# A change to a kernel

A Trainium2 kernel in raw Bass. Each change is traced through the code before it is run; then its result is given, and at the end why.

## The inputs

From the reference program:

~~~python
kernel_name = 'mk_vit_tower_d2_tok_img1024_r4_640e9c'
~~~

The reference program's inputs, by name, type and shape:

~~~text
x: float32 [64, 3, 128, 128]
L0_tok_W1: float32 [768, 256]
L0_tok_b1: float32 [256]
L0_tok_W2: float32 [256, 256]
L0_tok_b2: float32 [256]
L0_attn_Wq: float32 [256, 1024]
L0_attn_Wk: float32 [256, 1024]
L0_attn_Wv: float32 [256, 1024]
L0_attn_Wo: float32 [1024, 256]
L0_ffn_sh_gate: float32 [256, 128]
L0_ffn_sh_up: float32 [256, 128]
L0_ffn_sh_down: float32 [128, 256]
L0_ffn_r_gate: float32 [7, 256, 128]
L0_ffn_r_up: float32 [7, 256, 128]
L0_ffn_r_down: float32 [7, 128, 256]
L0_ffn_w_r: float32 [256, 7]
L0_ffn_b_r: float32 [7]
L0_ffn_routing_bias: float32 [7]
L1_attn_wq: float32 [256, 64]
L1_attn_bq: float32 [64]
L1_attn_wqc: float32 [64, 128]
L1_attn_bqc: float32 [128]
L1_attn_wqr: float32 [256, 128]
L1_attn_bqr: float32 [128]
L1_attn_wkv: float32 [256, 64]
L1_attn_bkv: float32 [64]
L1_attn_wkr: float32 [256, 128]
L1_attn_bkr: float32 [128]
L1_attn_wkc: float32 [64, 128]
L1_attn_bkc: float32 [128]
L1_attn_wv: float32 [64, 256]
L1_attn_bv: float32 [256]
L1_attn_wo: float32 [256, 256]
L1_attn_bo: float32 [256]
L1_ffn_router_weight: float32 [16, 256]
L1_ffn_router_bias: float32 [16]
L1_ffn_w_gate: float32 [16, 128, 256]
L1_ffn_w_up: float32 [16, 128, 256]
L1_ffn_w_down: float32 [16, 256, 128]
~~~

## The kernel

This version passes the check below. Parts that the changes do not touch are left out, as marked.

~~~python
import math
from dataclasses import dataclass
from contextlib import ExitStack
import numpy as np
import concourse.bass as bass
from concourse import mybir
F32 = mybir.dt.float32
F32R = mybir.dt.float32r
BF16 = mybir.dt.bfloat16
ALU = mybir.AluOpType
ACT = mybir.ActivationFunctionType
AX = mybir.AxisListType
P = 128
D = 256
KD = D // P
IMAGES = 64
SEQ = 64
TOKENS = IMAGES * SEQ
TILE = 512
# ... lines 20 to 22 left out
IMG_T = TILE // SEQ
# ... lines 24 to 27 left out
HEADS = 16
PAIRS = HEADS // 2
# ... lines 30 to 61 left out
SORTED = (BY_GROUP, BY_EXPERT, BY_EXPERT, BY_GROUP)
# ... lines 63 to 89 left out
def product3(eng, out, lhs, rhs, start=True, stop=True, skip=False):
    terms = ((0, 0), (0, 1), (1, 0))
    for n, (a, b) in enumerate(terms):
        mm = eng.matmul(out, lhs[a], rhs[b], start=start and n == 0, stop=stop and n == len(terms) - 1, skip_group_check=skip)
    return mm
def both_values(nc, two, most):
    _, values = nc.values_load_multi_w_load_instructions(two, engines=(mybir.EngineType.PE,), min_val=0, max_val=most)
    return values
class Core:
    def __init__(self, nc, ctx, dram):
# ... lines 100 to 108 left out
        self.mask = sb(ctx, "mask", [P, SEQ])
# ... lines 110 to 117 left out
    def sb(self, ctx, name, shape, dt=F32):
        return ctx.enter_context(self.nc.sbuf_tensor(name, shape, dt))
    def ps(self, ctx, name, shape):
        return ctx.enter_context(self.nc.psum_tensor(name, shape, F32))
    def sem(self, name):
        if self.early is None:
            return self.ctx.enter_context(self.nc.semaphore(name))
# ... lines 125 to 130 left out
def patch_phase(core, stages, w_qk):
    nc, d = core.nc, core.dram
    with ExitStack() as ctx:
# ... lines 134 to 138 left out
        b1, b2, earlier = sb("b1", [P, KD]), sb("b2", [P, D]), sb("earlier", [P, P])
# ... lines 140 to 210 left out
        def _(dve):
# ... lines 212 to 242 left out
            dve.tensor_copy(core.mask_bf[:].rearrange("p (i k) -> p i k", k=SEQ),
                            core.mask[:].rearrange("p (i k) -> p i k", i=1).broadcast_to([P, IMG_T, SEQ]))
# ... lines 245 to 284 left out
class Norm:
# ... lines 286 to 288 left out
        self.core = core
# ... lines 290 to 300 left out
    def invert(self, dve, blocks):
        cols = slice(*blocks)
        self.inversions += 1
        dve.wait_ge(self.root_done, self.inversions)
        dve.reciprocal(self.core.rstd[:, cols], self.core.var_eps[:, cols]).then_inc(self.inverted, 1)
# ... lines 306 to 335 left out
class Late:
    results: object
    rows: int
# ... lines 339 to 365 left out
        at = step - stage
        i = at if at < self.first_move else at - PAUSE0
        return [i] if 0 <= i < len(self.order) and self.at(i) == at else []
def shared_phase(core, experts, width, top_k, chunks, moves, combine_step, next_w, row_of, weight):
# ... lines 370 to 378 left out
    LOADS, STORES = 4, 2
    with ExitStack() as ctx:
# ... lines 381 to 540 left out
        def _(dve):
# ... lines 542 to 566 left out
            def add_shared(i):
                n, h = own_block(i), i
                dve.wait_ge(down, h + 1)
                rows = core.h[:, n:n + 2, :]
                dve.tensor_tensor(rows, rows, p_y[h % 2][:].rearrange("p (b n) -> p b n", n=D), ALU.add).then_inc(y_added, 1)
# ... lines 572 to 713 left out
        def _(pe):
# ... lines 715 to 720 left out
            def turn_pair(i):
                if plan.is_own[i]:
                    if plan.owns[i] >= CH // 2:
                        pe.wait_ge(xn_done, plan.owns[i] - CH // 2 + 1)
                    rows = [own_rows(own_block(i) + b) for b in range(2)]
                else:
                    x = plan.moves[i]
                    pe.wait_ge(loaded[x % LOADS], 16 * (x // LOADS + 1))
                    rows = [moved[x % LOADS][:, b, :] for b in range(2)]
                if i >= 2:
                    pe.wait_ge(xt_lo, i - 1)
                for k in range(KD):
                    for b in range(2):
                        last = pe.transpose(p_xt[i % 2][:, (2 * k + b) * P:(2 * k + b + 1) * P], rows[b][:, k * P:(k + 1) * P], core.ident[:])
# ... lines 735 to 783 left out
            def count_rows(c):
                chosen = slice(0, width * counts[c])
# ... lines 786 to 829 left out
        self.before = [sum(unit is not None for unit in self.units[:u]) for u in range(len(self.units))]
# ... lines 831 to 841 left out
def sorted_phase(core, experts, chunks, sorting, moves, combine_step, out):
# ... lines 843 to 858 left out
    LOADS, STORES = 4, 2
    with ExitStack() as ctx:
# ... lines 861 to 919 left out
        def _(sp):
# ... lines 921 to 924 left out
            def load(x):
# ... lines 926 to 931 left out
                sp.dma_start(moved[x % LOADS][:, :, 0:sorting[c].width()], d["rows"][c][2 * P * j:2 * P * (j + 1)].rearrange("(b p) n -> p b n", p=P))\
# ... lines 933 to 959 left out
        def _(pool):
# ... lines 961 to 972 left out
            def scatter(c):
                pool.wait_ge(routed, c + 1)
                for n in range(*chunks[c]):
                    for k in range(sorting[c].k):
                        pool.indirect_dma_start(out=d["rows"][c][0:rooms[c] * P],
# ... lines 978 to 1046 left out
        def _(dve):
# ... lines 1048 to 1091 left out
            def routing(c):
# ... lines 1093 to 1117 left out
                pairs = [(slice(0, GROUPS - far), slice(far, GROUPS), pick[far]) for far in range(1, GROUPS)]
# ... lines 1119 to 1222 left out
            def combine(g):
# ... lines 1224 to 1226 left out
                rows = core.h[:, first:first + by.entry, :]
                for k in range(by.k):
                    if k > 0:
                        dve.wait_ge(halfway, rounds[g] + k)
                    if by.members > 1:
                        last = dve.tensor_tensor(rows, rows, got[:, 2 * k:2 * k + 2, :], ALU.add)
                    else:
                        last = dve.scalar_tensor_tensor(rows[:, 0, :], got[:, k, :], weight[:, first, k:k + 1], rows[:, 0, :], ALU.mult, ALU.add)
# ... lines 1235 to 1277 left out
        def _(pe):
# ... lines 1279 to 1285 left out
            def turn_pair(i):
                if flow.is_own[i]:
                    if flow.owns[i] >= CH // 2:
                        pe.wait_ge(xn_done, flow.owns[i] - CH // 2 + 1)
                    rows = [own_rows(own_block(i) + b) for b in range(2)]
                else:
                    x = flow.moves[i]
                    pe.wait_ge(loaded[x % LOADS], 16 * (x // LOADS + 1))
                    rows = [moved[x % LOADS][:, b, :] for b in range(2)]
                if i >= 2:
                    pe.wait_ge(xt_lo, i - 1)
                for k in range(KD):
                    for b in range(2):
                        last = pe.transpose(p_xt[i % 2][:, (2 * k + b) * P:(2 * k + b + 1) * P], rows[b][:, k * P:(k + 1) * P], core.ident[:])
# ... lines 1300 to 1349 left out
            def count_rows(c):
                chosen = slice(0, sorting[c].lists * counts[c])
# ... lines 1352 to 1365 left out
                if flow.hidden(s - 1):
                    turn_hidden(s - 1)
                if flow.hidden(s - 2):
                    down_product(s - 2)
                for c in range(len(chunks)):
                    if s == flow.last_unit[flow.last_own[c]] + (0 if burst[c] > chosen_in[c] else chosen_in[c] + 1):
                        count_rows(c)
class Banks:
    def __init__(self, full, free, order, base=(0, 0), absent=()):
        self.full, self.free, self.order, self.base, self.absent = full, free, order, base, absent
    def before(self, t, place):
        bank = self.order[place]
        same = lambda places: sum(self.order[n] == bank for n in places)
        if is_first(t):
            return self.base[bank] + same(n for n in range(place) if n not in self.absent)
        return t * same(range(len(self.order))) + self.base[bank] + same(range(place)) - same(self.absent)
    def wait_free(self, eng, t, place):
        at_least(eng, self.free[self.order[place]], self.before(t, place))
    def wait_full(self, eng, t, place):
        eng.wait_ge(self.full[self.order[place]], self.before(t, place) + 1)
    def wait_read(self, eng, t, place):
        eng.wait_ge(self.free[self.order[place]], self.before(t, place) + 1)
def row_groups(a):
    return a[:].rearrange("p j i k -> p (j i) k")
def per_row(a):
    return a[:].rearrange("p (r k) -> p r k", k=1).broadcast_to([P, 2 * PAIRS, SEQ])
def flat3(a):
    return a[:].rearrange("p a n -> p (a n)")
PIECE = 1024
def split_pieces(pool, w_in, w, src, pieces, here, done):
    for n in range(pieces):
        if n >= 2:
            pool.wait_ge(done, 2 * n - 2)
        pool.dma_start(w_in[n % 2][:], src[n]).then_inc(here[n % 2], 16)
        if n >= 1:
            split_piece(pool, w_in, w, n - 1, here, done)
    split_piece(pool, w_in, w, pieces - 1, here, done)
def split_piece(pool, w_in, w, n, here, done):
    cols = slice(n * PIECE, (n + 1) * PIECE)
    pool.wait_ge(here[n % 2], 16 * (n // 2) + 16)
    pool.tensor_copy(w[0][:, cols], w_in[n % 2][:]).then_inc(done, 1)
    pool.wait_ge(done, 2 * n + 1)
    pool.tensor_tensor(w[1][:, cols], w_in[n % 2][:], w[0][:, cols].bitcast(F32), ALU.subtract).then_inc(done, 1)
def attention0_phase(core, w_in, w_qk):
    nc, d = core.nc, core.dram
    nb = HB0
    with ExitStack() as ctx:
        sb = lambda n, shape, dt=F32: core.sb(ctx, "a0_" + n, shape, dt)
        sem = lambda n: core.sem("a0_" + n)
        w_vo = [sb("w_hi", [P, 4 * PIECE], F32R), sb("w_lo", [P, 4 * PIECE], F32R)]
        xn = sb("xn", [P, CH, D])
        xt = [sb("xt_hi", [P, KD, TILE], F32R), sb("xt_lo", [P, KD, TILE], F32R)]
        qt, kt, v = sb("qt", [P, nb, TILE]), sb("kt", [P, nb, TILE]), sb("v", [P, CH, QKV0])
        s = [sb(f"s{i}", [P, PAIRS, 2, SEQ]) for i in range(CH)]
        mx, totals = sb("mx", [P, 2 * PAIRS]), [sb(f"total{i}", [P, 2 * PAIRS]) for i in range(CH)]
        pt = sb("pt", [P, PAIRS, P])
        ot = [sb("ot_hi", [P, nb, 2, SEQ], F32R), sb("ot_lo", [P, nb, 2, SEQ], F32R)]
        st = sb("st", [P, CH, DVE_BN])
        e_lo, zero = sb("e_lo", [P, WCOLS], F32R), sb("zero", [P, ROW])
        e_in, e_hi = w_in[0][:, 0:WCOLS], w_in[1][:, 0:WCOLS].bitcast(F32R)
        wr_in = [sb(f"wr_in{i}", [P, KD, n]) for i, n in enumerate((E0, E1))]
        p_s, p_t, p_o, p_j = (core.ps(ctx, "a0_" + n, [P, 2, TILE]) for n in ("S", "T", "O", "J"))
        norm = core.norm
        e_free, e_here, e_split, e_stored, filled, zeroed, r_here, r_hi = (
            sem(n) for n in ("e_free", "e_here", "e_split", "e_stored", "filled", "zeroed", "r_here", "r_hi"))
        blank = [(rows, first, min(first + 8, rows.shape[0] // P)) for rows in d["rows0"] + d["rows"] for first in range(0, rows.shape[0] // P, 8)]
        w_here, w_split = [sem("w_here0"), sem("w_here1")], sem("w_split")
        xn_done, turned, xt_hi, xt_lo, residual = (sem(n) for n in ("xn_done", "turned", "xt_hi_done", "xt_lo_done", "residual"))
        s_mm, masked, max_done, s_out, exp_done, soft, p_done = (sem(n) for n in ("s_mm", "masked", "max", "s_out", "exp", "soft", "p_done"))
        t_mm, pt_out, o_mm, ot_hi, ot_lo, added, stats = (
            sem(n) for n in ("t_mm", "pt_out", "o_mm", "ot_hi_done", "ot_lo_done", "added", "stats"))
        Q = [0, 2, 5, 7, 10, 12, 15, 17]
        K = [n + 1 for n in Q]
        W = [4, 9, 14, 20]
        V = [19] + list(range(21, 28))
        j = Banks([sem("j_full0"), sem("j_full1")], [sem("j_free0"), sem("j_free1")],
                  [n % 2 for n in range(28)], absent=W)
        def tail_before(c):
            bank = j.order[W[c]]
            return j.before(TILES, j.order.index(bank)) + sum(j.order[place] == bank for place in W[:c])
# ... lines 1446 to 1451 stand in the diff
            sp.wait_ge(e_free, 1)
            for e in range(SPLIT_EXPERTS):
                if e > 0:
                    sp.wait_ge(e_split, 2 * e)
                sp.dma_start(e_in, d["we"][e]).then_inc(e_here, 16)
                for part, have in ((0, e_hi), (1, e_lo[:])):
                    sp.wait_ge(e_split, 2 * e + 1 + part)
                    sp.dma_start(d["we_parts"][part, e], have.bitcast(F32)).then_inc(e_stored, 16)
                for rows, first, end in blank[e * len(blank) // SPLIT_EXPERTS:(e + 1) * len(blank) // SPLIT_EXPERTS]:
                    width = rows.shape[1]
                    sp.dma_start(rows[first * P:end * P].rearrange("(b p) n -> p b n", p=P),
                                 zero[:, 0:width].rearrange("p (b n) -> p b n", b=1).broadcast_to([P, end - first, width])).then_inc(filled, 16)
            sp.wait_ge(e_stored, 32 * SPLIT_EXPERTS)
            sp.wait_ge(filled, 16 * len(blank))
        @block.gpsimd
        def _(pool):
            pool.memset(zero[:], 0.0).then_inc(zeroed, 1)
            split_pieces(pool, w_in, w_vo, d["wa0"][4:8], 4, w_here, w_split)
            pool.wait_ge(zeroed, 1)
            pool.wait_ge(w_split, 8)
            pool.nop(nofuse=True).then_inc(e_free, 1)
            def split_expert(e):
                hold(pool, e_here, 16 * e + 16)
                if not is_first(e):
                    hold(pool, e_stored, 32 * e)
                pool.tensor_copy(e_hi, e_in).then_inc(e_split, 1)
                hold(pool, e_split, 2 * e + 1)
                pool.tensor_tensor(e_lo[:], e_in, e_hi.bitcast(F32), ALU.subtract).then_inc(e_split, 1)
            first = core.h[:, 0:CH, :]
            pool.tensor_tensor(first, first, core.xn0[:, :, 0:D], ALU.add).then_inc(residual, 1)
            pool.wait_ge(r_here, 96)
            for i in range(2):
                pool.tensor_copy(core.wr[i][0][:], wr_in[i][:]).then_inc(r_hi, 1)
            pool.wait_ge(r_hi, 2)
            for i in range(2):
                pool.tensor_tensor(core.wr[i][1][:], wr_in[i][:], core.wr[i][0][:].bitcast(F32), ALU.subtract)
            per_tile = SPLIT_EXPERTS // TILES
            for e in range(per_tile):
                split_expert(e)
            with pool.Fori(1, TILES) as t:
                hold(pool, xn_done, t)
                rows = core.h[:, bass.ds(CH * t, CH), :]
                pool.tensor_tensor(rows, rows, xn[:], ALU.add).then_inc(residual, 1)
                for e in range(per_tile):
                    split_expert(per_tile * t + e)
        @block.scalar
        def _(act):
            for i in range(2):
                act.dma_start(wr_in[i][:], d[f"wr{i}"]).then_inc(r_here, 16)
                for n in range(2):
                    act.dma_start(core.bias[i][n][:], d[f"rb{i}"][n].partition_broadcast(P)).then_inc(r_here, 16)
            def projected(t, place, out):
                j.wait_full(act, t, place)
                bank = j.order[place]
                act.copy(out, p_j[:, bank, :]).then_inc(j.free[bank], 1)
            def exp(g, c):
                act.wait_ge(s_out, g + 1)
                act.activation(s[c][:], s[c][:], ACT.Exp, scale=1.0 / math.sqrt(DK0)).then_inc(exp_done, 1)
            def turned_out(g):
                act.wait_ge(t_mm, g + 1)
                act.copy(flat3(pt), flat3(p_t)).then_inc(pt_out, 1)
            def output_high(g):
                act.wait_ge(o_mm, g + 1)
                act.copy(ot[0][:], p_o[:].rearrange("p i (j q) -> p j i q", q=SEQ)).then_inc(ot_hi, 1)
            def body(t, last=False):
                act.wait_ge(turned, t + 1)
                act.copy(flat3(xt[0]), flat3(p_o)).then_inc(xt_hi, 1)
                for b in range(nb):
                    if not is_first(t):
                        (turned_out, output_high)[b % 2](CH * (t - 1) + b // 2)
                    projected(t, Q[b], qt[:, b, :])
                    projected(t, K[b], kt[:, b, :])
                    if b == 1 and not is_first(t):
                        exp(CH * t - 1, CH - 1)
                    if b == 4 and is_first(t):
                        norm.root(act, norm.LATE)
                for c in range(CH):
                    for half in range(2):
                        projected(t, V[2 * c + half], v[:, c, half * TILE:(half + 1) * TILE])
                    if c < CH - 1:
# ... lines 1532 to 1541 left out
        def _(dve):
            def shift(g, c):
                scores = p_s[:].rearrange("p a (r k) -> p (a r) k", k=SEQ)
                masks = core.mask[:].rearrange("p (r k) -> p r k", r=1).broadcast_to([P, 2 * PAIRS, SEQ])
# ... lines 1546 to 1559 left out
            def output_low(g):
                dve.wait_ge(ot_hi, g + 1)
                dve.tensor_tensor(ot[1][:], p_o[:].rearrange("p i (j q) -> p j i q", q=SEQ), ot[0][:].bitcast(F32), ALU.subtract)\
# ... lines 1563 to 1569 left out
                row = core.h[:, bass.ds(CH * (t - 1) + c, 1), :].rearrange("p a n -> p (a n)")
                dve.tensor_tensor(row, row, p_j[:, bank, 0:D], ALU.add).then_inc(j.free[bank], 1)
            def statistics(t):
                row_statistics(dve, core, st, stats, t, CH * t, CH)
            def body(t, last=False):
                dve.wait_ge(xt_hi, t + 1)
                dve.tensor_tensor(flat3(xt[1]), flat3(p_o), flat3(xt[0]).bitcast(F32), ALU.subtract).then_inc(xt_lo, 1)
                if is_first(t):
                    norm.last_tiles(dve, st)
                else:
                    shift(CH * t - 1, 3)
                    softmax(CH * t - 3, 1)
                    output_low(CH * (t - 1))
                    softmax(CH * t - 2, 2)
                    dve.wait_ge(residual, t)
                    add(t, 0)
                    output_low(CH * (t - 1) + 1)
                    softmax(CH * t - 1, 3)
                if not last:
                    hold(dve, residual, t + 1)
                    normalise(dve, core, xn, t + 1).then_inc(xn_done, 1)
                if is_first(t):
                    norm.invert(dve, norm.LATE)
                if not is_first(t):
                    add(t, 1)
                    output_low(CH * (t - 1) + 2)
                    add(t, 2)
                    output_low(CH * (t - 1) + 3)
                g = CH * t
                shift(g, 0)
                if not is_first(t):
                    add(t, 3)
                shift(g + 1, 1)
                softmax(g, 0)
                shift(g + 2, 2)
                if not is_first(t) and not last:
                    bank = j.order[W[3]]
                    hold(dve, j.free[bank], j.before(t, W[3]) + 1)
                    statistics(t - 1)
            looped(dve, TILES, body)
            dve.wait_ge(stats, 3 * (TILES - 2))
            norm.request(dve, norm.EARLY)
            shift(CH * TILES - 1, 3)
            softmax(CH * TILES - 3, 1)
            dve.wait_ge(residual, TILES)
            for c in range(CH):
                output_low(CH * (TILES - 1) + c)
                if c == 0:
                    softmax(CH * TILES - 2, 2)
                    softmax(CH * TILES - 1, 3)
                if c == 1:
                    norm.first_rows(dve)
                if c == 2:
                    bank = j.order[W[3]]
                    dve.wait_ge(j.free[bank], j.before(TILES - 1, W[3]) + 1)
                    statistics(TILES - 2)
                add(TILES, c, tail=True)
        @block.tensor
        def _(pe):
            def queries_keys(t, b):
                for which, place in enumerate((Q[b], K[b])):
                    bank = j.order[place]
                    j.wait_free(pe, t, place)
                    for k in range(KD):
                        at = at_qk(b, which, k)
                        mm = product3(pe, p_j[:, bank, :], [part[:, at:at + P] for part in w_qk], [part[:, k, :] for part in xt],
                                      start=k == 0, stop=k == KD - 1)
                    mm.then_inc(j.full[bank], 1)
            def values_in(t, n):
                c, half = n // 2, n % 2
                bank = j.order[V[n]]
                j.wait_free(pe, t, V[n])
                for k in range(KD):
                    at = at_v(k, half)
                    mm = product3(pe, p_j[:, bank, :], [part[:, k, c * P:(c + 1) * P] for part in xt],
                                  [part[:, at:at + TILE] for part in w_vo], start=k == 0, stop=k == KD - 1)
                mm.then_inc(j.full[bank], 1)
            def scores(t, g, c):
                if c == 0:
                    j.wait_read(pe, t, Q[-1])
                    j.wait_read(pe, t, K[-1])
# ... lines 1651 to 1663 stand in the diff
                for b in range(PAIRS):
                    mm = pe.transpose(p_t[:, b // 4, (b % 4) * P:(b % 4 + 1) * P],
                                      s[c][:, b].rearrange("p i k -> p (i k)"), core.ident[:])
                mm.then_inc(t_mm, 1)
            def values(t, g, c):
                if c == 0:
                    j.wait_read(pe, t, V[-2])
                    j.wait_read(pe, t, V[-1])
                hold(pe, pt_out, g + 1)
                for b in range(PAIRS):
                    for img in range(2):
                        for head in range(2):
# ... lines 1676 to 1682 stand in the diff
                pe.wait_ge(ot_lo, CH * (t - 1) + c + 1)
                if tail:
                    pe.wait_ge(j.free[bank], tail_before(c))
                else:
                    j.wait_free(pe, t, W[c])
                for b in range(nb):
                    mm = product3(pe, p_j[:, bank, 0:D], [part[:, b].rearrange("p i q -> p (i q)") for part in ot],
                                  [part[:, at_o(b):at_o(b) + D] for part in w_vo], start=b == 0, stop=b == nb - 1)
                mm.then_inc(j.full[bank], 1)
            def body(t, last=False):
                g0 = CH * (t - 1)
                at_least(pe, xn_done, t)
                turn(pe, core, p_o, core.xn0 if is_first(t) else xn).then_inc(turned, 1)
                if not is_first(t):
                    scores(t - 1, g0 + CH - 1, CH - 1)
                    turn_probabilities(g0, 0)
                pe.wait_ge(xt_lo, t + 1)
                for b in range(nb):
                    queries_keys(t, b)
                    if not is_first(t):
                        c = b // 2
                        if b % 2 == 0:
                            values(t - 1, g0 + c, c)
                        elif c < CH - 1:
                            output(t, c)
                            turn_probabilities(g0 + c + 1, c + 1)
                g = CH * t
                if is_first(t):
                    pe.wait_ge(w_split, 8)
                values_in(t, 0)
                scores(t, g, 0)
                if not is_first(t):
                    output(t, CH - 1)
                for c in range(CH):
                    if c > 0:
                        values_in(t, 2 * c)
                    values_in(t, 2 * c + 1)
                    if c < CH - 2:
                        scores(t, g + c + 1, c + 1)
            looped(pe, TILES, body)
            scores(TILES - 1, CH * TILES - 1, CH - 1)
            turn_probabilities(CH * (TILES - 1), 0)
            for c in range(CH):
                g = CH * (TILES - 1) + c
                values(TILES - 1, g, c)
                if c < CH - 1:
                    turn_probabilities(g + 1, c + 1)
                output(TILES, c, tail=True)
def attention1_phase(core, w, late):
    nc, d = core.nc, core.dram
    with ExitStack() as ctx:
        sb = lambda n, shape, dt=F32: core.sb(ctx, "a1_" + n, shape, dt)
        sem = lambda n: core.sem("a1_" + n)
        xn = sb("xn", [P, CH, D])
        xt = [sb("xt_hi", [P, KD, TILE], F32R), sb("xt_lo", [P, KD, TILE], F32R)]
        comp = sb("comp", [P, TILE])
        comps = [sb("comp_hi", [P, IMG_T, 2, SEQ], F32R), sb("comp_lo", [P, IMG_T, 2, SEQ], F32R)]
        comp_twice = comp[:].rearrange("p (i a n) -> p i a n", a=1, n=SEQ).broadcast_to([P, IMG_T, 2, SEQ])
        rope = [sb(f"rope{i}", [P, TILE]) for i in range(4)]
        qt = [sb(f"qt{i}", [P, KD, TILE]) for i in range(2)]
        kz = [sb(f"kz{i}", [P, KD, IMG_T, 2, SEQ]) for i in range(2)]
        vz = [sb(f"vz{i}", [P, IMG_T, PAIRS, 2 * DK1]) for i in range(2)]
        s = [sb(f"s{i}", [P, PAIRS, 2, SEQ]) for i in range(CH)]
        mx, totals = sb("mx", [P, 2 * PAIRS]), [sb(f"total{i}", [P, 2 * PAIRS]) for i in range(CH)]
        pt = sb("pt", [P, PAIRS, P])
        ot = [sb("ot_hi", [P, KD, P], F32R), sb("ot_lo", [P, KD, P], F32R)]
        st = sb("st", [P, CH, DVE_BN])
        cos, sin, head_mask = sb("cos", [P, SEQ]), sb("sin", [P, SEQ]), sb("head_mask", [P, 2])
        bias = sb("bias", [P, 9])
        kc_bias = sb("kc_bias", [P, 2])
        bo = sb("bo", [P, D])
        late_rows = sb("late_rows", [P, late.chunk[1] - late.chunk[0], late.k, D])
        p_s, p_t, p_j = (core.ps(ctx, "a1_" + n, [P, 2, TILE]) for n in ("S", "T", "J"))
        p_o, p_w = (core.ps(ctx, "a1_" + n, [P, TILE]) for n in ("O", "W"))
        norm = core.norm
        c_in, zeros, kc_ready = sem("c_in"), sem("zeros"), sem("kc_bias_done")
        late_in, late_half, late_added = sem("late_in"), sem("late_half"), sem("late_added")
        xn_done, turned, xt_hi, xt_lo, residual = (sem(n) for n in ("xn_done", "turned", "xt_hi_done", "xt_lo_done", "residual"))
        comp_hi, comp_lo, rope_sum, roped = (sem(n) for n in ("comp_hi_done", "comp_lo_done", "rope_sum", "roped"))
        row_tile, max_done, s_out, exp_done, summed, inverse, p_done = (
# ... lines 1763 to 1775 left out
        def _(pool):
# ... lines 1777 to 1780 left out
            def add_bias(t):
                if not is_first(t):
                    hold(pool, xn_done, t)
                rows = core.h[:, bass.ds(CH * t, CH), :]
                pool.tensor_tensor(rows, rows, bo[:].rearrange("p (c n) -> p c n", c=1).broadcast_to([P, CH, D]), ALU.add)\
# ... lines 1786 to 1793 left out
            def late_gather(n):
                for k in range(late.k):
                    pool.indirect_dma_start(out=late_rows[:, n - late.chunk[0], k, :], out_offset=None, in_=late.results,
                                            in_offset=bass.IndirectOffsetOnAxis(ap=late.row_of[:, n, k:k + 1], axis=0),
                                            bounds_check=late.rows - 1, oob_is_err=False).then_inc(late_in, 16)
# ... lines 1799 to 1830 left out
        def _(act):
# ... lines 1832 to 1843 left out
            def queries_keys(n, u):
                by_image = lambda a: a.rearrange("p (i n) -> p i n", n=SEQ)
                act.wait_ge(rope_sum, 2 * n + 2)
                act.activation(qt[u][:, 1, :], rope[0][:], ACT.Gelu)
                for head in range(2):
                    done = act.activation(kz[u][:, 1, :, head, :], by_image(rope[2][:]), ACT.Gelu, scale=head_mask[:, head:head + 1])
                done.then_inc(roped, 1)
                j.wait_full(act, n, QC)
                act.activation(qt[u][:, 0, :], p_j[:, 1, :], ACT.Gelu, bias=bias[:, 5:6]).then_inc(j.free[1], 1)
                j.wait_full(act, n, KC)
                for head in range(2):
                    done = act.activation(kz[u][:, 0, :, head, :], by_image(p_j[:, 0, :]), ACT.Gelu,
                                          scale=head_mask[:, head:head + 1], bias=kc_bias[:, head:head + 1])
                done.then_inc(j.free[0], 1)
            def values_out(n, u):
                for i, place in enumerate(V):
                    bank = j.order[place]
                    j.wait_full(act, n, place)
                    for head in range(2):
                        rows, cols = slice(SEQ * head, SEQ * (head + 1)), slice(head * DK1, (head + 1) * DK1)
                        done = act.copy(vz[u][rows, 2 * i:2 * i + 2, :, cols],
                                        p_j[rows, bank, :].rearrange("p (i j f) -> p i j f", i=2, f=2 * DK1)[:, :, :, cols])
# ... lines 1866 to 1869 left out
            def turned_out(g):
                act.wait_ge(t_mm, g + 1)
                act.copy(flat3(pt), flat3(p_t)).then_inc(pt_out, 1)
# ... lines 1873 to 1919 left out
        def _(dve):
# ... lines 1921 to 1927 left out
            def rotate(n, i):
# ... lines 1929 to 1932 left out
                dve.scalar_tensor_tensor(rope[i][:].rearrange("p (i n) -> p i n", n=SEQ),
                                         p_j[:, bank, :].rearrange("p (i n) -> p i n", n=SEQ), bias[:, 1 + i:2 + i],
                                         table[:].rearrange("p (i n) -> p i n", i=1).broadcast_to([P, IMG_T, SEQ]),
                                         ALU.add, ALU.mult).then_inc(j.free[bank], 1)
            def shift(g, c):
                scores = p_s[:].rearrange("p a (r k) -> p (a r) k", k=SEQ)
# ... lines 1939 to 2033 left out
        def _(pe):
# ... lines 2035 to 2040 left out
            def from_rows(n, i):
# ... lines 2042 to 2046 left out
                for k in range(KD):
                    mm = product3(pe, p_j[:, bank, :], weights(at_x(i, k), P), [part[:, k, :] for part in xt],
                                  start=k == 0, stop=k == KD - 1)
                mm.then_inc(j.full[bank], 1)
# ... lines 2051 to 2056 left out
            def values_in(n):
                for half, place in enumerate(V):
                    bank = j.order[place]
                    j.wait_free(pe, n, place)
                    for i in range(2):
                        twice = [part[:, 2 * half + i].rearrange("p a n -> p (a n)") for part in comps]
                        mm = product3(pe, p_j[:, bank, i * D:(i + 1) * D], twice, weights(at_v, D))
                    mm.then_inc(j.full[bank], 1)
            def scores(n, u, g, c):
# ... lines 2066 to 2069 left out
                for bank in range(2):
                    pe.matmul(p_s[:, bank, :], core.ident_bf[:], core.mask_bf[:], start=True, stop=False, skip_group_check=True)
                for q in range(4):
                    rows, bank = slice(32 * q, 32 * q + 32), q % 2
                    if q >= 2:
                        pe.wait_ge(row_tile, 4 * g + q - 1)
                    for b in range(KD):
                        for i in range(2):
                            img, at = 2 * c + i, (scored(b, q) % 4) * P
                            mm = pe.matmul(p_s[SEQ * i:SEQ * (i + 1), bank, at:at + P], qt[u][rows, b, img * SEQ:(img + 1) * SEQ],
                                           kz[u][rows, b, img].rearrange("p a k -> p (a k)"), start=False, stop=True, skip_group_check=True)
                    mm.then_inc(row_tile, 1)
            def turn_probabilities(g, c):
                pe.wait_ge(p_done, g + 1)
                for b in range(PAIRS):
                    mm = pe.transpose(p_t[:, b // 4, (b % 4) * P:(b % 4 + 1) * P],
                                      s[c][:, b].rearrange("p i k -> p (i k)"), core.ident[:])
                mm.then_inc(t_mm, 1)
            def values(t, u, g, c):
# ... lines 2089 to 2092 left out
                for b in range(KD):
                    for i in range(2):
                        for q in range(4):
                            mm = pe.matmul(p_o[32 * q:32 * q + 32, b * P + i * SEQ:b * P + (i + 1) * SEQ],
                                           vz[u][:, 2 * c + i, 4 * b + q, :], pt[:, scored(b, q), i * SEQ:(i + 1) * SEQ],
                                           start=True, stop=True)
                mm.then_inc(o_mm, 1)
            def output(g):
                at_least(pe, added, g)
                pe.wait_ge(ot_lo, g + 1)
                for b in range(KD):
                    mm = product3(pe, p_w[:, 0:D], [part[:, b] for part in ot],
                                  weights(at_o(b), D), start=b == 0, stop=b == KD - 1)
                mm.then_inc(w_mm, 1)
# ... lines 2107 to 2161 left out
def swap_halves(w):
    half = w.shape[-1] // 2
    return np.concatenate([w[..., half:], w[..., :half]], axis=-1)
def rope_tables():
    inv = (1.0 / np.float32(10000.0) ** (np.arange(0, P, 2, dtype=np.float32) / np.float32(P))).astype(np.float32)
    freqs = np.arange(SEQ, dtype=np.float32)[:, None] * inv[None, :]
# ... lines 2168 to 2195 left out
        core = Core(nc, ctx, dram)
# ... lines 2197 to 2212 left out
def kernel(**inputs):
# ... lines 2214 to 2239 left out
    at = np.arange(SEQ)
# ... lines 2241 to 2243 left out
    dram = {k[3:]: nc.dram_tensor(k, v.shape, F32, kind="ExternalInput").ap() for k, v in arrays.items()}
    dram["we_parts"] = nc.dram_tensor("we_parts", (2, SPLIT_EXPERTS, P, WCOLS), F32).ap()
    rooms = [most_blocks((high - low) * P, 2, E0 - 1) * P for low, high in CHUNKS0]
    dram["rows0"] = [nc.dram_tensor(f"rows0_{c}", (rows, D), F32).ap() for c, rows in enumerate(rooms)]
    dram["results0"] = [nc.dram_tensor(f"results0_{c}", (rows, D), F32).ap() for c, rows in enumerate(rooms)]
    rooms = [by.rooms(chunk) * P for by, chunk in zip(SORTED, CHUNKS)]
    dram["rows"] = [nc.dram_tensor(f"rows{c}", (rows, SORTED[c].width()), F32).ap() for c, rows in enumerate(rooms)]
    dram["results"] = [nc.dram_tensor(f"results{c}", (rows, D), F32).ap() for c, rows in enumerate(rooms)]
# ... lines 2252 to 2254 left out
    return r.results[0]["out_h"].reshape(IMAGES, SEQ, D)
~~~

## The check

Each version is built for the chip and then run in the instruction-level simulator with its race detector on. The run must end, and the outputs must be finite and agree with the reference within bounds. A version can fail by a data race, a semaphore race, a deadlock, NaN or inf, wrong values, a read of memory that it has not written, or a refusal by the build. The simulator fills memory that was never written with NaN and refuses most reads of bytes that still belong to an earlier tile.

## Change 1, to the kernel above

~~~diff
--- before.py
+++ after.py
@@ -1446,6 +1446,7 @@
         at_qk = lambda b, which, k: ((b * 2 + which) * KD + k) * P
         at_v = lambda k, half: k * QKV0 + half * TILE
         at_o = lambda b: 2 * PIECE + b * D
+        half_of = lambda b, head: (b + head) % 2
         block = ctx.enter_context(nc.Block())
         @block.sync
         def _(sp):
@@ -1651,13 +1652,16 @@
                 if not is_first(g):
                     hold(pe, masked, g)
                 for turn_of in range(2):
-                    for n in range(8):
-                        for bank in range(2):
-                            head = (bank + turn_of) % 2
-                            b, img = 4 * bank + n // 2, 2 * c + n % 2
-                            rows, cols = slice(64 * head, 64 * head + 64), slice(img * SEQ, (img + 1) * SEQ)
-                            mm = pe.matmul(p_s[rows, bank, n * SEQ:(n + 1) * SEQ], qt[rows, b, cols], kt[rows, b, cols],
-                                           start=True, stop=True)
+                    for two in range(2):
+                        for i in range(2):
+                            img = 2 * c + i
+                            for bank in range(2):
+                                head = (bank + turn_of) % 2
+                                rows, cols = slice(64 * head, 64 * head + 64), slice(img * SEQ, (img + 1) * SEQ)
+                                for b in (4 * bank + 2 * two, 4 * bank + 2 * two + 1):
+                                    half, n = half_of(b, head), 2 * (b % 4) + i
+                                    mm = pe.matmul(p_s[64 * half:64 * half + 64, bank, n * SEQ:(n + 1) * SEQ], qt[rows, b, cols], kt[rows, b, cols],
+                                                   start=True, stop=True)
                 mm.then_inc(s_mm, 1)
             def turn_probabilities(g, c):
                 pe.wait_ge(p_done, g + 1)
@@ -1676,7 +1680,7 @@
                             rows = slice(64 * img, 64 * img + 64)
                             mm = pe.matmul(p_o[64 * head:64 * head + 64, img, b * SEQ:(b + 1) * SEQ],
                                            v[rows, c, (2 * b + head) * DK0:(2 * b + head + 1) * DK0],
-                                           pt[rows, b, head * SEQ:(head + 1) * SEQ], start=True, stop=True)
+                                           pt[rows, b, half_of(b, head) * SEQ:(half_of(b, head) + 1) * SEQ], start=True, stop=True)
                 mm.then_inc(o_mm, 1)
             def output(t, c, tail=False):
                 bank = j.order[W[c]]
~~~

### Trace

1. The diff, hunk by hunk.
- Hunk 1 adds `half_of = lambda b, head: (b + head) % 2` in `attention0_phase`. It is a name only.
- Hunk 2 rewrites the loops of `scores`. It changes the order of the matmuls into `p_s` (two banks, `[P, 2, TILE]`) and moves the output partitions from `rows` to `64 * half:64 * half + 64`. The inputs `qt`, `kt` keep `rows`. `s_mm` stays on the last `mm`.
- Hunk 3 changes the `pt` columns that `values` reads, from `head` to `half_of(b, head)`. The `p_o` output, `v` and `o_mm` are unchanged.

2. Does the new nest write the same set of blocks? The old nest ran 2 × 8 × 2 = 32 matmuls. The new nest runs `turn_of` 2 × `two` 2 × `i` 2 × `bank` 2 × `b` 2 = 32.
- Old mapping: `b = 4 * bank + n // 2` and `img = 2 * c + n % 2`, so `n = 2 * (b % 4) + i`. The new `n` is the same expression.
- For a fixed `b` and `i`, `bank = b // 4`. The two values of `turn_of` give both heads, and `(b + head) % 2` then gives both halves.
- Each (half, bank, n) block of 64 partitions × 64 columns is written exactly once: 2 × 2 × 8 = 32 blocks. They fill all 128 partitions and 512 columns of each bank, so `shift` finds no unwritten part of `p_s`.

3. The first trips by hand, with `c = 0`, `turn_of = 0`, `two = 0`, `i = 0`:
- bank 0, head 0, input partitions 0–63. `b = 0` gives half 0, n 0: output partitions 0–63, columns 0–63. `b = 1` gives half 1, n 2: partitions 64–127, columns 128–191.
- bank 1, head 1, input partitions 64–127. `b = 4` gives half 1, n 0. `b = 5` gives half 0, n 2.
- Middle trip, the end of `turn_of = 0` (`two = 1`, `i = 1`): bank 0, head 0, `b = 2, 3` gives halves 0, 1 and n 5, 7. Bank 1, head 1, `b = 6, 7` gives halves 1, 0 and n 5, 7.
- First trip of `turn_of = 1`: bank 0, head 1, inputs 64–127. `b = 0` gives half 1, n 0, and `b = 1` gives half 0, n 2.
- Last trip: bank 1, head 0, `b = 7` gives half 1, n 7, columns 448–511. This ends at 512 fp32 values, the bank's edge.

4. Are the new operands legal? The output now starts at a different partition from the inputs, for example inputs at 0 and output at 64. The Trainium skill, "TensorE: Matmul & The Clock Gate", takes the tile's row from the start partition of the SBUF operands and its column from the start of the PSUM output, each at 0, 32, 64 or 96. Both inputs start at `64 * head` and the output starts at `64 * half`, so the tiles are (0,0), (0,64), (64,0) and (64,64), all allowed. The unchanged line `p_o[64 * head:64 * head + 64, img, ...]` with `v[rows, ...]` at `64 * img` already uses all four. The shapes stay K = 64, M = 64, N = 64, inside one bank.

5. Can one matmul's `start=True` spoil another block? Every score matmul has `start=True, stop=True`. A first matmul clears written-bits and leaves data alone, and no later matmul in `scores` adds onto an earlier one. Each block is overwritten once and kept.

6. Can two row tiles write one bank × quadrant at once? The Trainium skill, "PSUM — Partial Sum Buffer", warns that writes from different row tiles of one tiling mode into one bank × quadrant raise a collision, while different column tiles may share a bank.
- Inside one `turn_of`, `head = (bank + turn_of) % 2` ties each bank to one row tile. Only column tiles alternate within a bank.
- The exposure is the switch from `turn_of = 0` to 1, where no wait stands. Issue positions 12–13 are bank 0, row tile 0, on partitions 0–63 then 64–127. Positions 14–15 are bank 1, row tile 64. Positions 16–17 are bank 0, row tile 64, on partitions 64–127 then 0–63.
- In the old nest, bank 0 at `turn_of = 0` wrote partitions 0–63 and at `turn_of = 1` wrote 64–127, so within one call the two row tiles never shared a quadrant. Now position 13 (row tile 0, bank 0, partitions 64–127, columns 448–511) and position 16 (row tile 64, bank 0, partitions 64–127, columns 0–63) share bank and quadrants.

7. What stands between positions 13 and 16? Position 14 is tile (64,64) into bank 1, and position 16 is also tile (64,64). Position 16 needs new weights in the same array tile as position 14.
- The tensor engine page states that a weight load overlaps running matmuls when the row group differs, or when it goes to the background buffer. It also states that matmuls start and end in program order.
- Position 13 therefore ends no later than position 14. Position 16 streams through the same tile as 14, behind it.
- Bank 1 has the same form. Position 15 is tile (64,0) on partitions 0–63. Position 16 is row tile 64, and 17 is tile (64,0). Position 18 is bank 1, head 0, `b = 4`, half 0, tile (0,0). Positions 16 and 17 share 15's row group and lie between 15 and 18, but none of them uses position 18's tile.
- The bytes are disjoint in both cases. The printed code has no semaphore here, although `attention1_phase` uses `pe.wait_ge(row_tile, 4 * g + q - 1)` for exactly a bank revisited by another row tile. The bank 1 pair, 15 and 18, has only queue order.

8. Does that queue order separate them? Ending in order does not mean the later write starts after the earlier ends, since the tensor page shows matmuls of different row groups starting about 4 ns apart. Positions 15 and 18 are different row tiles writing bank 1, partitions 0–63, with no wait between them. This is the case the PSUM warning leaves to software, and it occurs on every call of `scores`, first at `g = 0`.

9. Values. For odd `b`, head 0's queries sit on partitions 64–127. The mask line shows one `core.mask` broadcast over all column groups. How the mask is built is left out. After the transpose of `s[c][:, b]`, `pt[:, b]` has (image, key) on partitions and (half, query) on columns. `values` picks column block `half_of(b, head)`: for `b = 1`, `head = 0` that is columns 64–127, matching step 3. The indexing agrees.

10. Semaphores. `hold(pe, masked, g)` and `mm.then_inc(s_mm, 1)` keep one increment per call, on the last matmul, which ends last.

11. Weighing. Coverage, operands, indexing and counts close. The open fault is the unsynchronised revisit of a bank × quadrant by the other row tile at the `turn_of` switch, which the old layout avoided through disjoint partitions. The forecast is that the race detector reports it as a PSUM bank conflict in the first `scores` call. A pass remains possible if the intervening matmuls count as separation.

Verdict before the run: it fails with a data race (chance of passing: 40 in 100).

### Result

The version failed with a data race.

~~~text
PsumBankConflict: PSUM bank conflict (core 0): PE WRITE(a0_S) and the earlier PE WRITE(a0_S) both use PSUM bank 0, partitions 64-95, and nothing orders them: the earlier instruction is PE instruction #604 and engine PE is only synchronized with PE instructions through #584. PSUM collision: two Tensor Engine matmuls from different row tiles (stationary operands at SBUF partitions 0 and 64, tiling mode 64x64) write the same PSUM bank quadrant (partitions 64-127 and 64-127) without ordering. The PE array runs different row tiles of one tiling mode concurrently; on trn2 this is NRT error 1004 (PSUM_COLLISION) at 4 or more fp32 columns per matmul and silently wrong sums at 1-2 columns.
Prior Instruction I-2079 :  PE Matmult out=[dt.float32@a0_S_set+65984:[[1024, 64], [1, 64]]] in=[dt.float32@a0_kt_set+1600:[[4096, 64], [1, 64]], dt.float32@a0_qt_set+1600:[[4096, 64], [1, 64]]] start_tensor_calc=True stop_tensor_calc=True tile_size=(64, 64) tile_position=(0, 64) 
Current Instruction I-2082 :  PE Matmult out=[dt.float32@a0_S_set+65536:[[1024, 64], [1, 64]]] in=[dt.float32@a0_kt_set+262144:[[4096, 64], [1, 64]], dt.float32@a0_qt_set+262144:[[4096, 64], [1, 64]]] start_tensor_calc=True stop_tensor_calc=True tile_size=(64, 64) tile_position=(64, 64) 
~~~

## Trying a fix

Step 6 found this. I-2079 is its position 13 (`a0_S` offset 65984, column 448, tile (0, 64)) and I-2082 its position 16 (offset 65536, column 0, tile (64, 64)). The `turn_of` switch needs a completion wait. `values` keeps one row tile per bank and needs none.

~~~diff
--- before.py
+++ after.py
@@ -1448,4 +1448,5 @@
         at_o = lambda b: 2 * PIECE + b * D
         half_of = lambda b, head: (b + head) % 2
+        row_turn = sem("row_turn")
         block = ctx.enter_context(nc.Block())
         @block.sync
@@ -1653,4 +1654,7 @@
                     hold(pe, masked, g)
                 for turn_of in range(2):
+                    if turn_of == 1:
+                        mm.then_inc(row_turn, 1)
+                        pe.wait_ge(row_turn, g + 1)
                     for two in range(2):
                         for i in range(2):
~~~

Matmuls complete in order, so the increment on the last matmul of `turn_of = 0` covers all sixteen, for both banks. `scores` runs once per `g` in rising order, so the count is `g + 1`; `masked` separates the calls. The risks are one more semaphore, whose allocation is partly left out, a loop-valued wait in a new place, and a value error that the conflict hid. The first weighs most, and a pass is likely. Chance of passing: 85 in 100.

The patched version passed the check.

The pass confirms that one completed count at the `turn_of` switch orders both banks, and that the new `half_of` indexing gives right values; the patched version was not run on a chip. The patch cures the fault and keeps the whole layout. It gives up all overlap across the switch: the first bank 0 matmul of `turn_of = 1` also waits for the last bank 1 matmuls, which that pair did not need.

## Why change 1 failed

The Trainium skill, "PSUM — Partial Sum Buffer", gives the rule that decides: matmuls from different row tiles of one tiling mode must not write one bank × quadrant without synchronisation, even on disjoint columns. Before the change, `p_s[rows, ...]` kept each row tile on its own partitions. The hazard is real on trn2: the page reports error 1004 for such overlapping writes; this pair's overlap on a chip is not run.

The trace in hindsight. Step 6 decided it: its pair is the reported one.

Step 7 says "The bank 1 pair, 15 and 18, has only queue order". That is true of the pair, but the contrast with bank 0 is false. Positions 13 and 16 also have queue order alone, and the detector gives no credit for position 14 sharing position 16's tile. Step 8 therefore argued from the later pair; position 16 is met before 18.

Step 11's doubt is settled: intervening matmuls do not count as separation. Step 9 rested on left-out mask lines; the patched version keeps its indexing and passed the comparison of values.

To carry over. When a change to tiled matmuls alters which row tile writes which PSUM bank or partitions, or in what order, list for each bank × quadrant the row tiles that write it. Where two row tiles of one tiling mode share one, look between them for a wait that covers the earlier matmul's completion, or an explicit drain, since disjoint columns and queue order do not separate them.
